# A change to a kernel

A Trainium2 kernel in Tile. Each change is traced through the code before it is run; then its result is given, and at the end why.

## The inputs

From the reference program:

~~~python
kernel_name = 'mk_gps_d1_gnn_r16_367c94'
~~~

The reference program's inputs, by name, type and shape:

~~~text
x: float32 [6250, 256]
src: int32 [100000]
dst: int32 [100000]
edge_weight: float32 [100000]
L0_gnn_W: float32 [256, 256]
L0_gnn_b: float32 [256]
L0_gnn_gamma: float32 [256]
L0_gnn_beta: float32 [256]
L0_mix_Wq: float32 [256, 256]
L0_mix_Wkv: float32 [512, 256]
L0_mix_Wproj: float32 [256, 256]
L0_mix_bproj: float32 [256]
L0_ffn_gate_w: float32 [256, 16]
L0_ffn_gate_b: float32 [16]
L0_ffn_w1: float32 [16, 256, 512]
L0_ffn_b1: float32 [16, 512]
L0_ffn_w2: float32 [16, 512, 256]
L0_ffn_b2: float32 [16, 256]
L0_ffn_gamma: float32 [256]
L0_ffn_beta: float32 [256]
~~~

## The kernel

This version passes the check below. Parts that the changes do not touch are left out, as marked.

~~~python
import heapq
from contextlib import ExitStack
import concourse.bass as bass
import concourse.tile as tile
from concourse import mybir
from concourse._compat import with_exitstack
from concourse.bass import IndirectOffsetOnAxis
from concourse.masks import make_identity
F32 = mybir.dt.float32
BF = mybir.dt.bfloat16
I32 = mybir.dt.int32
I16 = mybir.dt.int16
AF = mybir.ActivationFunctionType
OP = mybir.AluOpType
AX = mybir.AxisListType
P = 128
N = 6250
D = 256
NT = (N + P - 1) // P
NFULL = N // P
GRP = 4
NG = (NT + GRP - 1) // GRP
HEAD = 32
EPS = 1e-5
E_ALL = 100000
EP = 125
EC = E_ALL // EP
BLK = 256
NB = (E_ALL + NT * (BLK - 1)) // BLK
NCOL = NB * BLK // P
DEGC = 8
NE = 16
F = 512
FJ = F // P
KB = (2 * N + NE * (BLK - 1)) // BLK
WROW = 2 * F + FJ * D + FJ + D
def rows(t):
    return min(P, N - t * P)
def bucket(nc, pool, psum, key, n_buckets, n_blocks, pos, blk_of, ones, before):
    v = nc.vector
    p, n = key.shape
    cnt = pool.tile([p, n_buckets], F32, name="cnt")
    one_b = pool.tile([p, n], BF, name="one_b")
    v.memset(one_b, 1.0)
    v.memset(pos, 1.0)
    for t in range(n_buckets):
        hit = pool.tile([p, n], BF, name="hit", bufs=3)
        v.tensor_scalar(hit, key, float(t), None, op0=OP.is_equal, op1=OP.add,
                        accum_out=cnt[:, t:t + 1])
    tot = psum.tile([p, 64], F32, name="tot")
    nc.tensor.matmul(tot[:, :n_buckets], ones[:p, :p], cnt, start=True, stop=True)
    pre = psum.tile([p, 64], F32, name="pre")
    nc.tensor.matmul(pre[:, :n_buckets], before[:p, :p], cnt, start=True, stop=True)
    nblk_i = pool.tile([p, n_buckets], I32, name="nblk_i")
    v.tensor_scalar(nblk_i, tot[:, :n_buckets], float(BLK - 1), None, op0=OP.add)
    v.tensor_scalar(nblk_i, nblk_i, 8, None, op0=OP.logical_shift_right)
    nblk = pool.tile([p, n_buckets], F32, name="nblk")
    v.tensor_copy(nblk, nblk_i)
    first = pool.tile([p, n_buckets], F32, name="first")
    v.tensor_tensor_scan(first, ones[:p, :n_buckets], nblk, 0.0, op0=OP.mult, op1=OP.add)
    v.tensor_sub(first, first, nblk)
    base = pool.tile([p, n_buckets], F32, name="base")
    v.scalar_tensor_tensor(base, first, float(BLK), pre[:, :n_buckets], op0=OP.mult, op1=OP.add)
    for t in range(n_buckets):
        hit = pool.tile([p, n], BF, name="hit", bufs=3)
        v.tensor_scalar(hit, key, float(t), None, op0=OP.is_equal)
        run = pool.tile([p, n], F32, name="run", bufs=2)
        v.tensor_tensor_scan(run, one_b, hit, base[:, t:t + 1], op0=OP.mult, op1=OP.add)
        v.copy_predicated(pos, hit.bitcast(I16), run)
    iota_b = pool.tile([p, n_blocks], F32, name="iota_b")
# ... lines 71 to 75 left out
CPR = 8
EW = CPR * P
ER = (E_ALL + EW - 1) // EW
NCH = (E_ALL + P - 1) // P
NCA = ER * CPR
PADC = E_ALL - (ER - 1) * EW
NWIN = NCH // CPR + 2
HI = P // 16
HB = 168
NB3 = 2 * D
LAG = 6
PHASES = (8, 12, 16, 20, 24, 28, 32, 36, 40, 46, NT)
CUT = 36
AFTER = PHASES.index(CUT) + 1
FIRST, USUAL = 2 * PHASES[AFTER] + 5, 2 * NT + 16
MOST = P
RES = 24
WA = 2 * F
def group_of(c):
    return (c + CPR // 2) // CPR
def load_rows(eng, t, a):
    n = (ER - 2) * EW
    eng.dma_start(t[:ER - 2, :], a[:n].rearrange("(p c) -> p c", p=ER - 2))
    eng.dma_start(t[ER - 2:ER - 1, :], a[n:n + EW].rearrange("(p c) -> p c", p=1))
    eng.dma_start(t[ER - 1:ER, :PADC], a[n + EW:].rearrange("(p c) -> p c", p=1))
def columns(nc, pool, ident, rows_e, o):
    for h in range(2):
        tp = pool.tile([P, CPR // 2, ER], F32, name="tpe", bufs=2)
        for j in range(CPR // 2):
            c0 = (h * CPR // 2 + j) * P
            nc.tensor.transpose(tp[:, j, :], rows_e[:, c0:c0 + P], ident[:ER, :ER])
        nc.scalar.copy(o.rearrange("e (p j) -> e j p", j=CPR)[:, h * CPR // 2:(h + 1) * CPR // 2, :], tp)
class Weave:
    def __init__(self):
        self.steps, self.count = [], 0
    def add(self, at, piece):
        heapq.heappush(self.steps, (at, self.count, piece))
        self.count += 1
    def run(self, slot):
        while self.steps and self.steps[0][0] <= slot:
            at, n, piece = heapq.heappop(self.steps)
            wait = next(piece, None)
            if wait is not None:
                heapq.heappush(self.steps, (slot + wait, n, piece))
@with_exitstack
def gps_layer(ctx: ExitStack, tc: tile.TileContext, x, src, dst, ew, **rest):
    nc = tc.nc
    v = nc.vector
    top = ctx.enter_context(tc.tile_pool(name="top", bufs=1))
    X = top.tile([P, NT, D], F32, name="X")
    rows3 = top.tile([P, 3, EW], F32, name="rows3")
    loc_e, src_e, ew_e = rows3[:ER, 0, :], rows3[:ER, 1, :].bitcast(I32), rows3[:ER, 2, :]
    ident = top.tile([P, P], F32, name="ident")
    loc_t = top.tile([P, NCA], F32, name="loc_t")
    w_t = top.tile([P, NCA], F32, name="w_t")
    flag = top.tile([1, 1], I32, name="flag")
    with tc.tile_pool(name="chk", bufs=1) as cp, \
            tc.tile_pool(name="chk_ps", bufs=1, space=bass.MemoryType.PSUM) as cps, by_hand(tc):
        dst_e = cp.tile([ER, EW], I32, name="dst_e")
# ... lines 135 to 144 left out
        lo = cp.tile([ER, CPR], F32, name="lo")
# ... lines 146 to 148 left out
        one = cp.tile([ER, 1], F32, name="one")
        v.memset(one, 1.0)
        scratch = cp.tile([ER, 1], F32, name="scratch")
# ... lines 152 to 157 left out
        ends = cp.tile([ER, 2], F32, name="ends")
        v.tensor_reduce(ends[:, 0:1], loc_e, axis=AX.X, op=OP.max)
        v.tensor_reduce(ends[:, 1:2], loc_e, axis=AX.X, op=OP.min)
        outside = cp.tile([ER, 2], F32, name="outside")
        v.tensor_scalar(outside[:, 0:1], ends[:, 0:1], float(P), None, op0=OP.is_ge)
        v.tensor_scalar(outside[:, 1:2], ends[:, 1:2], 0.0, None, op0=OP.is_lt)
        n_out = cps.tile([1, 2], F32, name="n_out")
        nc.tensor.matmul(n_out, one, outside, start=True, stop=True)
        tot = cp.tile([1, 1], F32, name="tot")
# ... lines 167 to 174 left out
def by_hand(tc):
    return tc.manual_schedule(engines={mybir.EngineType.PE, mybir.EngineType.DVE, mybir.EngineType.Activation,
                                       mybir.EngineType.SP})
@with_exitstack
def windowed_layer(ctx: ExitStack, tc: tile.TileContext, X, rows3, ident, loc_t, w_t, W, b, gamma, beta, wqT, wkvT, wprojT, bproj,
# ... lines 180 to 184 left out
    def bcast(ap, n):
        return bass.AP(tensor=ap.tensor, offset=ap.offset, ap=[[0, P], [1, n]])
    keep = ctx.enter_context(tc.tile_pool(name="w_keep", bufs=1))
    dram = ctx.enter_context(tc.tile_pool(name="w_dram", bufs=1, space=bass.MemoryType.DRAM))
    hs = dram.tile([N, D], F32, name="w_hs")
    xslots = dram.tile([(MOST + 1) * P, D], F32, name="w_xslots")
    yslots = dram.tile([(MOST + 1) * P, D], F32, name="w_yslots")
    hand = ctx.enter_context(ExitStack())
    hand.enter_context(by_hand(tc))
    def one(shape, name, dt=F32):
        return keep.tile(shape, dt, name=name)
# ... lines 196 to 212 left out
    before = one([P, P], "before")
# ... lines 214 to 231 left out
    def constants():
        v.memset(ones, 1.0)
        v.tensor_scalar(before, iota_row, iota_p, None, op0=OP.is_gt)
        v.tensor_scalar(tok, tok, float(N), 64.0, op0=OP.is_ge, op1=OP.mult)
        v.memset(eps_t, EPS)
        v.memset(mv1[:, NFULL, :], 1.0)
        v.memset(mv2, 1.0)
        v.memset(logits[:, NFULL, :], 0.0)
        v.memset(usual, 1.0)
        v.memset(ones3, 1.0)
    def stats(pool, mv, src_tile):
        r = src_tile.shape[0]
        st = pool.tile([P, 6], F32, name="bnst", bufs=4)
        v.bn_stats(st[:r], src_tile)
        v.bn_aggr(mv, st[:r])
    def inv_std(pool, rs, var):
        sd = pool.tile([P, rs.shape[1]], F32, name="sd", bufs=2)
        p = rs.shape[0]
        act(sd[:p], var, AF.Sqrt, bias=eps_t[:p], scale=1.0)
        v.reciprocal(rs, sd[:p])
    def minus_mean(nm, mv, rs):
        v.scalar_tensor_tensor(nm, mv[:, :, 0], -1.0, rs, op0=OP.mult, op1=OP.mult)
    msg = ctx.enter_context(ExitStack())
    wp = msg.enter_context(tc.tile_pool(name="w_wts", bufs=1))
    def weight(ap, n, name, home=None):
        w = wp.tile([P, 2, n], F32, name=name) if home is None else home
        nc.sync.dma_start(w, ap.rearrange("(k p) n -> p k n", p=P))
        return w
    early = wp.tile([P, 2 * WROW], F32, name="early")
    used = [0]
    def part(*shape):
        n = 1
        for d in shape:
            n *= d
        a = early[:, used[0]:used[0] + n]
        used[0] += n
        if len(shape) == 2:
            a = a.rearrange("p (a b) -> p a b", a=shape[0])
        return a
# ... lines 271 to 277 left out
    par = wp.tile([P, 2, D], F32, name="par")
    for i, a in enumerate((gamma, beta)):
        nc.sync.dma_start(par[:, i, :], bcast(a, D))
    gb = wp.tile([P, NE], F32, name="gb")
    nc.sync.dma_start(gb, bcast(gate_b, NE))
    def fill(a, first, end):
        zero = zero_b.bitcast(F32)
        for s in range(first, end, 8):
            q = min(8, end - s)
            nc.sync.dma_start(a[s * P:(s + q) * P, :].rearrange("(p q) c -> p q c", q=q),
                              zero[:, None, :].to_broadcast([P, q, D]))
            yield 8
    SOON = 88
    for _ in fill(xslots, 0, SOON):
        pass
    with tc.tile_pool(name="deg", bufs=1) as sp, \
            tc.tile_pool(name="deg_ps", bufs=1, space=bass.MemoryType.PSUM) as sps:
        spread = sp.tile([16, 8, P], F32, name="spread")
# ... lines 296 to 298 left out
        rowf = sp.tile([1, NB3], F32, name="rowf")
        nc.scalar.dma_start(rowf[:, :D], b.rearrange("(p c) -> p c", p=1))
        nc.scalar.dma_start(rowf[:, D:2 * D], bproj.rearrange("(p c) -> p c", p=1))
        row3 = sp.tile([1, 3, NB3], BF, name="row3")
        loc_i = sp.tile([P, NCA], I16, name="loc_i")
        v.tensor_copy(loc_i, loc_t)
        lo_i = sp.tile([P, NCA], I16, name="lo_i")
        hi_i = sp.tile([P, NCA], I16, name="hi_i")
        v.tensor_scalar(lo_i, loc_i, 15, None, op0=OP.bitwise_and)
        v.tensor_scalar(hi_i, loc_i, 4, None, op0=OP.logical_shift_right)
        lo_b = sp.tile([P, NCA], BF, name="lo_b")
        hi_b = sp.tile([P, NCA], BF, name="hi_b")
        v.tensor_copy(lo_b, lo_i)
        v.tensor_copy(hi_b, hi_i)
        def thirds(o, a):
            left = sp.tile([P, NCA], F32, name="left", bufs=2)[:a.shape[0], :a.shape[1]]
            v.tensor_copy(o[:, 0, :], a)
            v.tensor_sub(left, a, o[:, 0, :])
            v.tensor_copy(o[:, 1, :], left)
            v.tensor_sub(left, left, o[:, 1, :])
            v.tensor_copy(o[:, 2, :], left)
        w3 = sp.tile([P, 3, NCA], BF, name="w3")
        thirds(w3, w_t)
        SA = 32
        sums_ = sp.tile([P, SA], F32, name="sums_")
        minus = sp.tile([P, SA], F32, name="minus")
        squares = sp.tile([P, SA], F32, name="squares")
        def two_sums():
            for t0 in range(0, SA, 8):
                for t in range(t0, t0 + 8):
                    act(sp.tile([P, D], F32, name="unread", bufs=2), X[:, t, :], AF.Identity,
                        accum_out=sums_[:, t:t + 1])
                act(minus[:, t0:t0 + 8], sums_[:, t0:t0 + 8], AF.Identity, scale=-1.0 / D)
                for t in range(t0, t0 + 8):
                    act(sp.tile([P, D], F32, name="unread", bufs=2), X[:, t, :], AF.Square,
                        bias=minus[:, t:t + 1], accum_out=squares[:, t:t + 1])
        deg = sps.tile([16, 3, 512], F32, name="deg")
        for i in range(3):
            nc.tensor.matmul(deg[:, i, :3 * HB], zero_b[:, :16], zero_b[:, :3 * HB], start=True, stop=False)
        C = NCA // 4
        c0 = 0
        for n in (C // 2, C // 2, C, C, C):
            lo1 = sp.tile([P, 16, C], BF, name="lo1", bufs=2)
            for i in range(16):
                v.tensor_scalar(lo1[:, i, :n], lo_b[:, c0:c0 + n], float(i), None, op0=OP.is_equal)
            hw = sp.tile([P, HI, 3, C], BF, name="hw", bufs=2)
# ... lines 345 to 358 left out
            if c0 == 0:
                sf = sp.tile([ER, EW], F32, name="sf")
# ... lines 361 to 370 left out
        for t in range(SA, NT):
            r = rows(t)
            halves[t] = sp.tile([P, 6], F32, name="bnst", bufs=4)
# ... lines 374 to 379 left out
        deg16 = sp.tile([16, 3, HB], F32, name="deg16")
# ... lines 381 to 385 left out
        dps = sps.tile([P, NT], F32, name="dps")
# ... lines 387 to 389 left out
        sdeg = sp.tile([P, NT], F32, name="sdeg")
# ... lines 391 to 394 left out
    sums = msg.enter_context(tc.tile_pool(name="w_sums", bufs=1))
    Q = sums.tile([P, NT, D], F32, name="Q")
    TG = 7
# ... lines 398 to 410 left out
    mp = msg.enter_context(tc.tile_pool(name="w_msg", bufs=4))
    aps = msg.enter_context(tc.tile_pool(name="acc_ps", bufs=2, space=bass.MemoryType.PSUM))
    ps = msg.enter_context(tc.tile_pool(name="mix_ps", bufs=6, space=bass.MemoryType.PSUM))
    def bank(name):
        return ps.tile([P, 512], F32, name=name, tag="bank")
    def transposes(dst_ps, src_tile):
        r = src_tile.shape[0]
        for k in range(2):
            nc.tensor.transpose(dst_ps[:, k, :r], src_tile[:, k * P:(k + 1) * P], ident[:r, :r])
    v.tensor_scalar(par, par, 0.5, None, op0=OP.mult)
# ... lines 421 to 424 left out
    XA = 5
# ... lines 426 to 429 left out
    M = wp.tile([P, 2, D], F32, name="M")
    ksum = wp.tile([P, D], F32, name="ksum")
    kx = []
    def attend(t):
# ... lines 434 to 439 left out
        xnT = mp.tile([P, 2, P], F32, name="xnT", bufs=2)
# ... lines 441 to 445 left out
        e = mp.tile([P, 2, D], F32, name="two_a", bufs=2)
        pos = mp.tile([P, 2, D], F32, name="two_b", bufs=2)
        act(e[:r].rearrange("p a c -> p (a c)"), kq[:r], AF.Exp)
        act(pos[:r].rearrange("p a c -> p (a c)"), kq[:r], AF.Relu)
        kf = mp.tile([P, D], F32, name="row", bufs=3)
# ... lines 451 to 457 left out
    def context():
# ... lines 459 to 462 left out
        kxT = mp.tile([P, 2, D], F32, name="two_b", bufs=2)
# ... lines 464 to 488 left out
    def add_bias(a, o):
        r, n = a.shape
        nc.tensor.matmul(a, ones3[:, :r], bias3[:, o:o + n], start=False, stop=True)
    RING = 8
    hTs = [wp.tile([P, F], F32, name=f"hT{j}") for j in range(2)]
    ring = [wp.tile([P, D], F32, name=f"agg{j}") for j in range(RING)]
    def agg(t):
        return hTs[t // 2][:, t % 2 * D:(t % 2 + 1) * D] if t < 4 else ring[(t - 4) % RING]
    begun, summed, read = set(), set(), set()
    def own_term(t):
        r = rows(t)
        nc.sync.dma_start(agg(t)[:r], hs[t * P:t * P + r, :])
        yield 4
        nc.scalar.mul(agg(t)[:r], agg(t)[:r], dinv[:r, t:t + 1])
        begun.add(t)
    def residual(ts_):
        n, t0, t1 = len(ts_), ts_[0], ts_[-1] + 1
        R = [rows(t) for t in ts_]
        r0 = R[0]
        assert R == n * [r0]
        mv = mp.tile([P, n, 2], F32, name="mv", bufs=3)
        rs = mp.tile([P, n], F32, name="rs", bufs=3)
        v.memset(mv, 1.0)
        def two(name, bufs):
            return mp.tile([P, 2, D], F32, name=name, bufs=bufs)[:, :n, :]
        def turned(sources, name, bufs):
            tp = bank("tp").rearrange("p (k c) -> p k c", k=2)
            for i in range(n):
                for k in range(2):
                    nc.tensor.transpose(tp[:, k, i * P:i * P + r0], sources[i][:, k * P:(k + 1) * P], ident[:r0, :r0])
            o = mp.tile([P, 2, 2 * P], F32, name=name, bufs=bufs)
            w = (n - 1) * P + r0
            nc.scalar.copy(o[:, :, :w], tp[:, :, :w])
            return o
# ... lines 523 to 529 left out
        den = mp.tile([P, 16], F32, name="den", bufs=2)[:r0, :8 * n]
# ... lines 531 to 578 left out
        for i, t in enumerate(ts_):
            y.append(mp.tile([P, D], F32, name="row", bufs=3))
# ... lines 581 to 589 left out
    def state(name):
        s = {"fill": one([P, NE], f"fill_{name}"), "had": one([P, NE], f"had_{name}"),
             "open": one([P, NE], f"open_{name}"), "next": one([P, 1], f"next_{name}"),
             "queue": one([P, 1], f"queue_{name}"), "code": one([P, 1], f"code_{name}"),
             "last": one([P, 1], f"last_{name}"),
             "rows": one([1, 2, P], f"rows_{name}", I32)}
        for a in ("fill", "had", "open", "next", "queue", "code", "last"):
            v.memset(s[a], 0.0)
        return s
    s = state("s")
    def top2(a, b):
# ... lines 601 to 604 left out
        key = mp.tile([P, n, 2], F32, name="key", bufs=1)
        best = mp.tile([P, n, 2], F32, name="best", bufs=1)
        hit = mp.tile(full, F32, name="top_hit", bufs=1)
# ... lines 608 to 620 left out
    def small(name, n=NE, dt=F32):
        return mp.tile([P, n], dt, name=name, bufs=1)
    def listed(ps_row, lo, hi, closed):
        code = mp.tile([1, P], I32, name="code_i", bufs=1)[:, lo:hi]
        v.tensor_tensor(code, ps_row[0:1, lo:hi], iota_row[0:1, lo:hi], op=OP.add)
        v.tensor_scalar(s["rows"][:, 1, lo:hi], code, 8, None, op0=OP.logical_shift_right)
        v.tensor_scalar(s["rows"][:, 1, lo:hi], s["rows"][:, 1, lo:hi], float(NE - 1), float(P), op0=OP.min, op1=OP.mult)
        v.tensor_scalar(code, code, 255, None, op0=OP.bitwise_and)
        if not closed:
            past = small("past", P)[0:1, lo:hi]
            v.tensor_scalar(past, iota_row[0:1, lo:hi], s["queue"][0:1, :], 256.0, op0=OP.is_ge, op1=OP.mult)
            v.tensor_tensor(code, code, past, op=OP.add)
        v.tensor_scalar(s["rows"][:, 0, lo:hi], code, float(MOST), float(P), op0=OP.min, op1=OP.mult)
    def route(a, b, lo, hi, fresh, part, flush):
        n2 = 2 * (b - a)
        big = [P, NE, n2]
        def each(c):
            return c[:, :, None].to_broadcast(big)
        key = (yield from top2(a, b)).rearrange("p t k -> p (t k)")
        hits = mp.tile(big, BF, name="hits", bufs=1)
# ... lines 641 to 644 left out
        run = mp.tile(big, F32, name="run", bufs=1)
# ... lines 646 to 666 left out
        some = small("some")
        v.tensor_scalar(some, left_i, 0.0, None, op0=OP.is_gt)
        new = small("new")
        v.tensor_tensor(new, whole, some, op=OP.add)
# ... lines 671 to 711 left out
        if not fresh:
            over = mp.tile(big, F32, name="over", bufs=1)
# ... lines 714 to 723 left out
        begin = mp.tile([P, NE, 2], F32, name="begin", bufs=1)[:, :, :m]
        d = mp.tile([P, NE * 2 + 1], F32, name="d", bufs=1)[:, :NE * m + 1]
        d2 = d[:, 1:].rearrange("p (e i) -> p e i", i=m)
        v.tensor_copy(begin[:, :, 0], start)
        v.tensor_copy(d[:, 0:1], s["last"])
# ... lines 729 to 738 left out
        add = small("add", 1)
        v.tensor_reduce(add, step, axis=AX.X, op=OP.add)
# ... lines 741 to 750 left out
        if not flush:
# ... lines 752 to 756 left out
            v.tensor_copy(s["last"], d[:, NE * m:])
# ... lines 758 to 762 left out
            v.tensor_tensor(s["open"], s["open"], first, op=OP.add)
    def scatter(n, a, b, ahead, kind, each):
        places = {}
        def norm(t):
            places[t] = homes[kind].take()
            r = rows(t)
            act(places[t]()[:r], X[:r, t, :], AF.Identity, bias=nm2[:r, t:t + 1], scale=rs2[:r, t:t + 1])
        first = len(homes[kind].free) if kind == "got" else 4
        for t in range(a, min(b, a + first)):
            norm(t)
            yield 1
        yield ahead - min(b - a, first)
        for t in range(a, b):
            r = rows(t)
            y = places[t]()
            for k in range(2):
                i = nc.gpsimd.indirect_dma_start(
                    out=xslots, out_offset=IndirectOffsetOnAxis(ap=slot_i[:r, t, k:k + 1], axis=0),
                    in_=y[:r], in_offset=None).ins
                for m in range(n + 1):
                    tc.declare_no_dep(i, group=f"tokens_{m}", reason="every token has slots of its own")
                tc.declare_no_dep(i, group="loads", reason="blocks that are read are full")
                tc.add_to_no_dep_group(f"tokens_{n}", i)
                if k == 0:
                    yield each
            homes[kind].give(places[t])
            if t + first < b:
                norm(t + first)
            yield each
    def token_weights(a, b):
        ex = mp.tile([P, NT], F32, name="ex", bufs=1)[:, a:b]
        act(ex, w12[:, a:b, 1], AF.Exp)
        yield 2
        v.tensor_scalar(w12[:, a:b, 1], ex, 1.0, None, op0=OP.add)
        v.reciprocal(w12[:, a:b, 0], w12[:, a:b, 1])
        v.tensor_mul(w12[:, a:b, 1], ex, w12[:, a:b, 0])
    loaded = {}
    issued = [None]
    def sync(to, source):
        issued[0] = nc.sync.dma_start(to, source).ins
        return issued[0]
    stores = {}
    def expert(n, j, homes, bank, gap):
        def row(i):
            if not loaded.get(i):
                _, regs = nc.values_load_multi_w_load_instructions(
                    s["rows"][0:1, i, j:min(j // 8 * 8 + 8, ends[j])], engines=[mybir.EngineType.SP],
                    min_val=0, max_val=(MOST if i == 0 else NE - 1) * P,
                    skip_runtime_bounds_check_because="bounded by a minimum where it is computed")
                loaded[i] = list(regs)
            return loaded[i].pop(0)
        at, slots = row(1), row(0)
# ... lines 815 to 860 left out
        if n is not None:
            tc.declare_no_dep(i, group="stores", reason="every block has rows of its own", keep=[before_it])
            tc.add_to_no_dep_group("stores", i)
            stores[j] = i
            if j >= FIRST:
                tc.declare_no_dep(i, group="gathers", reason="later blocks hold no token of the first tiles")
                tc.add_to_no_dep_group("late", i)
        homes["y"].give(y_)
    def combine(ts_, homes, pool, last):
        n = len(ts_)
        mv = pool.tile([P, n, 2], F32, name="mv", bufs=3)
        rs = pool.tile([P, n], F32, name="rs", bufs=3)
        v.memset(mv, 1.0)
        both = pool.tile([P, 2, D], F32, name="xn2", bufs=3)
        got, ys = {}, []
        for i, t in enumerate(ts_):
            r = rows(t)
            for k in range(2):
                got[i, k] = homes["got"].take()
                g = nc.gpsimd.indirect_dma_start(
                    out=got[i, k]()[:r], out_offset=None, in_=yslots,
                    in_offset=IndirectOffsetOnAxis(ap=slot_i[:r, t, k:k + 1], axis=0)).ins
                if t < CUT and FIRST - 1 in stores:
                    tc.declare_no_dep(g, group="late", reason="later blocks hold no token of the first tiles")
                    tc.add_manual_dep(g, stores[FIRST - 1].name, mybir.DependencyInfo(mybir.DependencyClass.Sync, mybir.DependencyReason.DATA), reason="the last of their blocks")
                    tc.add_to_no_dep_group("gathers", g)
            y = both[:, i, :]
            act(y[:r], X[:r, t, :], AF.Identity, bias=nm2[:r, t:t + 1], scale=rs2[:r, t:t + 1])
            ys.append(y)
            yield 1
        yield 4
        for i, t in enumerate(ts_):
            r, y = rows(t), ys[i]
            for k in range(2):
                v.scalar_tensor_tensor(y[:r], got[i, k]()[:r], w12[:r, t, k:k + 1], y[:r], op0=OP.mult, op1=OP.add)
                homes["got"].give(got[i, k])
            stats(pool, mv[:r, i, :], y[:r])
            yield 2
        inv_std(pool, rs, mv[:, :, 1])
        yield 1
        for i, t in enumerate(ts_):
            r, y = rows(t), ys[i]
            v.scalar_tensor_tensor(y[:r], y[:r], mv[:r, i, 0:1], last[:r, 0, :], op0=OP.subtract, op1=OP.mult)
            v.scalar_tensor_tensor(y[:r], y[:r], rs[:r, i:i + 1], last[:r, 1, :], op0=OP.mult, op1=OP.add)
            o = pool.tile([P, D], F32, name="row", bufs=3)
            v.tensor_add(o[:r], y[:r], X[:r, t, :])
            sync(out[t * P:t * P + r, :], o[:r])
            yield 2
    class Places:
        def __init__(self, *places):
            self.free = list(places)
        def take(self):
            for i, (tiles, get) in enumerate(self.free):
                if read.issuperset(tiles):
                    place = self.free.pop(i)
                    return Place(place)
            raise AssertionError(f"no place {slot} {[list(a[0]) for a in self.free]} {sorted(read)}")
        def give(self, place):
            self.free.append(place.place)
    class Place:
        def __init__(self, place):
            self.place = place
        def __call__(self):
            return self.place[1]()
    def spare(t, n=1):
        return range(t, t + n), lambda: Q[:, t:t + n, :].rearrange("p t c -> p (t c)")
    homes = {"token": Places(*[spare(t) for t in range(4)]),
             "x": Places(*[spare(t) for t in (4, 5, 6)]),
             "xT": Places(spare(7), spare(8)),
             "hT": Places(*[((), lambda j=j: hTs[j]) for j in range(2)]),
             "y": Places(spare(13), spare(34)),
             "w": Places(((), lambda: early[:, :WROW]), ((), lambda: early[:, WROW:]), spare(14, 10), spare(24, 10)),
             "got": Places(*[spare(t) for t in range(35, NT)])}
    weave = Weave()
    PRE = 14
    at = -PRE
    for t in range(NT):
        weave.add(int(at), attend(t))
        at += 2.3 if at < 0 else 3.6
    at = int(at) + 6
    weave.add(at, context())
    at += 12
    fill_at = 4
    for a, first in (yslots, 0), (xslots, SOON):
        weave.add(fill_at, fill(a, first, MOST + 1))
        fill_at += 8 * ((MOST + 8 - first) // 8)
    summed_at = {}
    def sum_from(t):
        weave.add(max(16 * t - 4, summed_at.get(t - RING, -4) + 1 if t >= 4 + RING else -4), own_term(t))
    for t in range(4 + RING):
        sum_from(t)
    block, ends, scattered = 0, {}, 0
    a = lo = 0
    for n, b in enumerate(PHASES):
        flush = b == NT
        for t0 in range(a, b, 2):
            t1 = min(b, t0 + 2)
            at = max(at, min(NCH, 16 * t1 + 4) + LAG + 3)
            weave.add(at, residual(range(t0, t1)))
            last_at = at
            for t in range(t0, t1):
                summed_at[t] = at + 3
                if t + RING < NT and t >= 4:
                    sum_from(t + RING)
            at += 10
        hi = USUAL if flush else 2 * b - (9 if n < AFTER else -1 if n == AFTER else 4)
        ready = max(last_at + RES, scattered - 2)
        weave.add(ready, route(a, b, lo, hi, n == 0, n == AFTER, flush))
        if flush or n == AFTER:
            weave.add(ready + 6, token_weights(*((CUT, NT) if flush else (0, CUT))))
        slow = 0 if flush else 1
        weave.add(ready + 2, scatter(n, a, b, 9, "token" if slow else "got", slow))
        scattered = ready + 11 + 2 * (b - a) * slow
        ready += 14 + (2 * (b - a) * slow)
        for j in range(lo, hi):
            ends[j] = hi
            block = max(block + (7 if n <= AFTER else 4), ready)
            weave.add(block, expert(n, j, homes, bank, (4, 3) if n < 3 else (5, 4)))
            if j == FIRST - 1:
                ready_a = block + 18
        lo, a = hi, b
    last = par
    def load_last():
        nc.sync.dma_start(last[:, 0, :], bcast(f_gamma, D))
        nc.sync.dma_start(last[:, 1, :], bcast(f_beta, D))
        return
        yield
    weave.add(last_at + RES, load_last())
    at = max(ready_a, last_at + RES)
    for t0 in range(0, NT, 2):
        if t0 == CUT:
            at = max(at, block + 18)
        weave.add(at, combine(range(t0, min(NT, t0 + 2)), homes, mp, last))
        at += 5
    hrow = rows3.rearrange("p a (i d) -> p (a i) d", d=D)
    NROW = 3 * EW // D
    hrows, hots, accs = {}, {}, {}
    slot = -PRE
    while slot < NCH + LAG or weave.steps:
        for t in range(NT * (slot + PRE) // PRE, NT * (slot + PRE + 1) // PRE if slot < 0 else 0):
            table(t)
        c = slot
        if 0 <= c < NCH:
            hrows[c] = hrow[:, c % NROW, :]
            nc.gpsimd.indirect_dma_start(
                out=hrows[c], out_offset=None, in_=hs,
                in_offset=IndirectOffsetOnAxis(ap=src_t[:, c:c + 1], axis=0))
            hots[c] = mp.tile([P, P], F32, name="hot", bufs=LAG + 2)
# ... lines 1009 to 1011 left out
        if 0 <= c < NCH:
# ... lines 1013 to 1015 left out
            if begin:
                accs[g] = aps.tile([P, D], F32, name="acc")
            nc.tensor.matmul(accs[g], hots.pop(c), hrows.pop(c), start=begin, stop=end)
            if end:
                acc = accs.pop(g)
                t = (g - 1) // 2
                parts = [(t, 0, P)] if g % 2 else [(t, P // 2, P), (t + 1, 0, P // 2)]
                for t, p0, p1 in parts:
                    p1 = min(p1, rows(t)) if 0 <= t < NT else 0
                    if p1 > p0:
                        assert t in begun and t not in summed, (slot, t, summed_at)
                        v.scalar_tensor_tensor(agg(t)[p0:p1], acc[p0:p1, :], dinv[p0:p1, t:t + 1], agg(t)[p0:p1],
                                               op0=OP.mult, op1=OP.add)
        weave.run(slot)
# ... lines 1030 to 1035 left out
    with tc.If(again), ExitStack() as tail:
        tail.enter_context(by_hand(tc))
        mp = tail.enter_context(tc.tile_pool(name="w_again", bufs=2))
        ps = tail.enter_context(tc.tile_pool(name="w_again_ps", bufs=8, space=bass.MemoryType.PSUM))
        last = mp.tile([P, 2, D], F32, name="last", bufs=1)
        nc.sync.dma_start(last[:, 0, :], bcast(f_gamma, D))
        nc.sync.dma_start(last[:, 1, :], bcast(f_beta, D))
        def places(n, size, name):
            tiles = [mp.tile([P, size], F32, name=f"{name}{j}", bufs=1) for j in range(n)]
            return Places(*[((), lambda t=t: t) for t in tiles])
        homes = {"x": places(4, D, "x"), "xT": places(2, D, "xT"), "hT": places(2, F, "hT"),
                 "y": places(2, D, "y"), "w": places(4, WROW, "w"), "got": places(8, D, "got")}
        weave = Weave()
        block = 0
        loaded.clear()
        stores.clear()
        row = bank("row")
        nc.tensor.matmul(row[0:1, :P], s["code"], ident, start=True, stop=True)
        listed(row, 0, MOST, True)
        for j in range(MOST):
            ends[j] = MOST
# ... lines 1057 to 1062 left out
        slot = 0
# ... lines 1064 to 1067 left out
def general_layer(ctx: ExitStack, tc: tile.TileContext, X, src, dst, ew, W, b, gamma, beta, wqT, wkvT,
# ... lines 1069 to 1071 left out
    def bcast(ap, n):
        return bass.AP(tensor=ap.tensor, offset=ap.offset, ap=[[0, P], [1, n]])
    keep = ctx.enter_context(tc.tile_pool(name="keep", bufs=1))
    dram = ctx.enter_context(tc.tile_pool(name="dram", bufs=1, space=bass.MemoryType.DRAM))
    hs = dram.tile([N, D], F32, name="hs")
    slots = dram.tile([P * NCOL, 3], I32, name="slots")
    xslots = dram.tile([KB * BLK, D], F32, name="xslots")
    yslots = dram.tile([KB * BLK, D], F32, name="yslots")
    ident = keep.tile([P, P], F32, name="ident")
    make_identity(nc, ident)
    iota_row = keep.tile([P, P], F32, name="iota_row")
    nc.gpsimd.iota(iota_row, pattern=[[1, P]], base=0, channel_multiplier=0,
                   allow_small_or_imprecise_dtypes=True)
    iota_p = keep.tile([P, 1], F32, name="iota_p")
    nc.gpsimd.iota(iota_p, pattern=[[0, 1]], base=0, channel_multiplier=1,
                   allow_small_or_imprecise_dtypes=True)
    ones = keep.tile([P, P], F32, name="ones")
    v.memset(ones, 1.0)
    before = keep.tile([P, P], F32, name="before")
    v.tensor_scalar(before, iota_row, iota_p, None, op0=OP.is_gt)
    eps_t = keep.tile([P, 1], F32, name="eps_t")
    v.memset(eps_t, EPS)
    heads = keep.tile([P, P], F32, name="heads")
# ... lines 1095 to 1097 left out
    dinv = keep.tile([P, NT], F32, name="dinv")
    tile_off = keep.tile([P, NB], I32, name="tile_off")
    mv1 = keep.tile([P, NT, 2], F32, name="mv1")
    v.memset(mv1, 1.0)
    rs1 = keep.tile([P, NT], F32, name="rs1")
    logits = keep.tile([P, NT, NE], F32, name="logits")
    v.memset(logits, 0.0)
    w12 = keep.tile([P, NT, 2], F32, name="w12")
    slot_i = keep.tile([P, NT, 2], I32, name="slot_i")
    wrow_i = keep.tile([P, KB], I32, name="wrow_i")
    last = keep.tile([P, 2, D], F32, name="last")
    AGG = keep.tile([P, NT, D], F32, name="AGG")
    v.memset(AGG[:, NFULL, :], 0.0)
    def stats(pool, mv, src_tile):
        r = src_tile.shape[0]
        st = pool.tile([P, 6], F32, name="bnst", bufs=4)
        v.bn_stats(st[:r], src_tile)
        v.bn_aggr(mv, st[:r])
    def inv_std(pool, rs, var):
        sd = pool.tile([P, rs.shape[1]], F32, name="sd", bufs=2)
        p = rs.shape[0]
        nc.scalar.activation(sd[:p], var, AF.Sqrt, bias=eps_t[:p], scale=1.0)
        v.reciprocal(rs, sd[:p])
    def normalise(dst_tile, src_tile, mv, rs):
        v.tensor_scalar(dst_tile, src_tile, mv[:, 0:1], rs, op0=OP.subtract, op1=OP.mult)
    edge = ctx.enter_context(ExitStack())
    epool = edge.enter_context(tc.tile_pool(name="edge", bufs=1, side="right"))
    pack = epool.tile([EP, EC, 3], I32, name="pack")
    packf = pack.bitcast(F32)
    addr = epool.tile([EP, EC], I32, name="addr")
    with tc.tile_pool(name="sort", bufs=1) as sp, \
            tc.tile_pool(name="sort_ps", bufs=1, space=bass.MemoryType.PSUM) as sps:
        dst_i = sp.tile([EP, EC], I32, name="dst_i")
        src_i = sp.tile([EP, EC], I32, name="src_i")
        ew_t = sp.tile([EP, EC], F32, name="ew_t")
# ... lines 1133 to 1135 left out
        empty = sp.tile([P, NCOL * 3], I32, name="empty")
# ... lines 1137 to 1143 left out
        tid_i = sp.tile([EP, EC], I32, name="tid_i")
        v.tensor_scalar(tid_i, dst_i, 7, None, op0=OP.logical_shift_right)
        tid = sp.tile([EP, EC], BF, name="tid")
        v.tensor_copy(tid, tid_i)
        loc_i = sp.tile([EP, EC], I32, name="loc_i")
# ... lines 1149 to 1152 left out
        pos = sp.tile([EP, EC], F32, name="pos")
        blk_of = sp.tile([EP, NB], F32, name="blk_of")
        bucket(nc, sp, sps, tid, NT, NB, pos, blk_of, ones, before)
        v.tensor_scalar(tile_off[:EP], blk_of, float(D), None, op0=OP.mult)
        pos_i = sp.tile([EP, EC], I32, name="pos_i")
# ... lines 1158 to 1168 left out
        deg = sps.tile([P, 64], F32, name="deg")
        for c0 in range(0, EC, DEGC):
            loc = sp.tile([EP, DEGC, P], F32, name="loc", bufs=2)
            v.tensor_tensor(loc, packf[:, c0:c0 + DEGC, 1:2].to_broadcast([EP, DEGC, P]),
                            iota_row[:EP, None, :].to_broadcast([EP, DEGC, P]), op=OP.is_equal)
            wt = sp.tile([EP, DEGC, NT], F32, name="wt", bufs=2)
# ... lines 1175 to 1181 left out
        sdeg = sp.tile([P, NT], F32, name="sdeg")
# ... lines 1183 to 1188 left out
    apool = attn.enter_context(tc.tile_pool(name="attn", bufs=1))
    qT = apool.tile([P, 2, N], F32, name="qT")
    with tc.tile_pool(name="proj", bufs=2) as wp, \
            tc.tile_pool(name="proj_ps", bufs=2, space=bass.MemoryType.PSUM) as ps, \
            tc.tile_pool(name="ctx_ps", bufs=1, space=bass.MemoryType.PSUM) as cps:
        def weight(ap, n, name):
            w = wp.tile([P, 2, n], F32, name=name, bufs=1)
            nc.scalar.dma_start(w, ap.rearrange("(k p) n -> p k n", p=P))
            return w
# ... lines 1198 to 1201 left out
        for i in range(2):
            va = wp.tile([P, 2, P + 1], F32, name=f"vaug{i}", bufs=1)
            v.memset(va[:, :, P:], 1.0)
            vaug.append(va)
        ctx_ps = [cps.tile([P, 512], F32, name=f"ctx{j}") for j in range(2)]
        def elu1(dst_tile, src_ps, shape, name):
            r, n = src_ps.shape
            e = wp.tile(shape, F32, name=name, bufs=1)
            v.tensor_scalar(e[:r, :n], src_ps, 0.0, None, op0=OP.min)
            nc.scalar.activation(e[:r, :n], e[:r, :n], AF.Exp)
            v.scalar_tensor_tensor(dst_tile, src_ps, 0.0, e[:r, :n], op0=OP.max, op1=OP.add)
        for g in range(NG):
            t0, t1 = g * GRP, min(NT, (g + 1) * GRP)
            n = min(N, t1 * P) - t0 * P
            xnT = wp.tile([P, 2, GRP * P], F32, name="xnT", bufs=1)
            for t in range(t0, t1):
                r, o = rows(t), (t - t0) * P
                xn = wp.tile([P, D], F32, name="xn", bufs=1)
                normalise(xn[:r], X[:r, t, :], mv1[:r, t, :], rs1[:r, t:t + 1])
                tp = ps.tile([P, 2, P], F32, name="tp")
# ... lines 1222 to 1224 left out
                kv = ps.tile([P, 2 * D], F32, name="kv")
# ... lines 1226 to 1230 left out
                kf = wp.tile([P, D], F32, name="kf", bufs=1)
                elu1(kf[:r], kv[:r, :D], [P, 512], "qe")
                hp = ps.tile([P, 512], F32, name="qh")
# ... lines 1234 to 1240 left out
            for j in range(2):
                qp = ps.tile([P, 512], F32, name="qh")
# ... lines 1243 to 1256 left out
        for g in range(NG):
            n0, n1 = g * 512, min(N, (g + 1) * 512)
            n = n1 - n0
            for j in range(2):
                num = ps.tile([P, 512], F32, name="kv")
                nc.tensor.matmul(num[:, :n], ctx_bd[:, j, :], qT[:, j, n0:n1], start=True, stop=True)
                den = ps.tile([P, 512], F32, name="qh")
                nc.tensor.matmul(den[:, :n], sum_bd[:, j, :], qT[:, j, n0:n1], start=True, stop=True)
                inv = wp.tile([P, 512], F32, name="qe", bufs=1)
# ... lines 1266 to 1269 left out
    with tc.tile_pool(name="msg", bufs=4) as mp, \
            tc.tile_pool(name="msg_ps", bufs=4, space=bass.MemoryType.PSUM) as ps:
        es = mp.tile([P, NCOL, 3], I32, name="es", bufs=1)
# ... lines 1273 to 1276 left out
        for k in range(NB):
# ... lines 1278 to 1283 left out
            part = ps.tile([P, D], F32, name="part")
            for u in range(2):
                c = 2 * k + u
                hrow = mp.tile([P, D], F32, name="hrow", bufs=8)
# ... lines 1288 to 1290 left out
                hot = mp.tile([P, P], F32, name="hot")
# ... lines 1292 to 1296 left out
    with tc.tile_pool(name="res", bufs=3) as ep, \
            tc.tile_pool(name="res_ps", bufs=2, space=bass.MemoryType.PSUM) as ps:
        par = ep.tile([P, 4, D], F32, name="par", bufs=1)
        for i, a in enumerate((b, gamma, beta, bproj)):
            nc.scalar.dma_start(par[:, i, :], bcast(a, D))
        gb = ep.tile([P, NE], F32, name="gb", bufs=1)
        nc.scalar.dma_start(gb, bcast(gate_b, NE))
        wproj_sb = ep.tile([P, 2, D], F32, name="wproj_sb", bufs=1)
        nc.scalar.dma_start(wproj_sb, wprojT.rearrange("(k p) n -> p k n", p=P))
        gw = ep.tile([P, 2, NE], F32, name="gw", bufs=1)
        nc.scalar.dma_start(gw, gate_w.rearrange("(k p) n -> p k n", p=P))
        RG = 7
        for t0 in range(0, NT, RG):
            ts_ = range(t0, t0 + RG)
            mv = ep.tile([P, RG, 2], F32, name="mv", bufs=2)
            rs = ep.tile([P, RG], F32, name="rs", bufs=2)
# ... lines 1313 to 1320 left out
            mv2 = ep.tile([P, RG, 2], F32, name="mv2", bufs=2)
            rs2 = ep.tile([P, RG], F32, name="rs2", bufs=2)
            v.memset(mv2, 1.0)
            for t in ts_:
# ... lines 1325 to 1329 left out
                xn = ep.tile([P, D], F32, name="xn")
# ... lines 1331 to 1333 left out
                mix = ps.tile([P, D], F32, name="mix")
# ... lines 1335 to 1337 left out
                m = ep.tile([P, D], F32, name="m")
# ... lines 1339 to 1344 left out
            for t in ts_:
                r, i = rows(t), t - t0
                normalise(AGG[:r, t, :], X[:r, t, :], mv2[:r, i, :], rs2[:r, i:i + 1])
                tp = ps.tile([P, 2, P], F32, name="tp")
                for k in range(2):
                    nc.tensor.transpose(tp[:, k, :r], AGG[:r, t, k * P:(k + 1) * P], ident[:r, :r])
                yT = ep.tile([P, 2, P], F32, name="yT")
                nc.scalar.copy(yT[:, :, :r], tp[:, :, :r])
                gl = ps.tile([P, NE], F32, name="gl")
# ... lines 1354 to 1357 left out
    with tc.tile_pool(name="gate", bufs=1) as gp, \
            tc.tile_pool(name="gate_ps", bufs=1, space=bass.MemoryType.PSUM) as gps:
        full = [P, NT, NE]
        ie = iota_row[:, None, :NE].to_broadcast(full)
        key = gp.tile([P, NT, 2], F32, name="key")
        top = gp.tile([P, NT, 2], F32, name="top")
        hit = gp.tile(full, F32, name="top_hit")
# ... lines 1365 to 1373 left out
        ex = gp.tile([P, NT], F32, name="ex")
        nc.scalar.activation(ex, w12[:, :, 1], AF.Exp)
        den = gp.tile([P, NT], F32, name="den")
# ... lines 1377 to 1379 left out
        tok = gp.tile([P, NT], F32, name="tok")
# ... lines 1381 to 1383 left out
        keyb = gp.tile([P, 2 * NT], BF, name="keyb")
        v.tensor_tensor(keyb.rearrange("p (t k) -> p t k", k=2), key,
                        tok[:, :, None].to_broadcast([P, NT, 2]), op=OP.add)
        pos = gp.tile([P, 2 * NT], F32, name="kpos")
        blk_of = gp.tile([P, KB], F32, name="kblk")
        bucket(nc, gp, gps, keyb, NE, KB, pos, blk_of, ones, before)
        v.tensor_scalar(slot_i.rearrange("p t k -> p (t k)"), pos, -1.0, None, op0=OP.add)
        v.tensor_scalar(wrow_i, blk_of, float(P), iota_p, op0=OP.mult, op1=OP.add)
# ... lines 1392 to 1399 left out
    with tc.tile_pool(name="ffn", bufs=2) as fp, \
            tc.tile_pool(name="ffn_ps", bufs=2, space=bass.MemoryType.PSUM) as ps:
        for k in range(KB):
            wt = fp.tile([P, WROW], F32, name="wt", bufs=3)
# ... lines 1404 to 1410 left out
            xs = fp.tile([P, 2, D], F32, name="xs", bufs=3)
            nc.sync.dma_start(xs, xslots[k * BLK:(k + 1) * BLK, :].rearrange("(u p) c -> p u c", p=P))
            tp = ps.tile([P, 2, BLK], F32, name="tp")
# ... lines 1414 to 1416 left out
            xT = fp.tile([P, 2, BLK], F32, name="xT")
            v.tensor_copy(xT, tp)
            hT = fp.tile([P, FJ, BLK], F32, name="hT")
            for j in range(FJ):
                hp = ps.tile([P, BLK], F32, name="hp")
# ... lines 1422 to 1425 left out
            y = fp.tile([P, 2, D], F32, name="y")
            for u in range(2):
                yp = ps.tile([P, D], F32, name="yp")
# ... lines 1429 to 1433 left out
    with tc.tile_pool(name="fin", bufs=3) as fp:
        RG = 7
        for t0 in range(0, NT, RG):
            mv = fp.tile([P, RG, 2], F32, name="mv", bufs=2)
            rs = fp.tile([P, RG], F32, name="rs", bufs=2)
            v.memset(mv, 1.0)
            for t in range(t0, t0 + RG):
                r = rows(t)
                y = AGG[:r, t, :]
                for k in range(2):
                    part = fp.tile([P, D], F32, name="part", bufs=6)
# ... lines 1445 to 1450 left out
            for t in range(t0, t0 + RG):
# ... lines 1452 to 1456 left out
                o = fp.tile([P, D], F32, name="o")
                v.tensor_add(o[:r], y, X[:r, t, :])
                nc.sync.dma_start(out[t * P:t * P + r, :], o[:r])
def kernel(**inputs):
# ... lines 1461 to 1481 left out
    for name, val in given.items():
        val = np.ascontiguousarray(val)
        arrays[f"in_{name}"] = val
        args[name] = nc.dram_tensor(f"in_{name}", val.shape, mybir.dt.from_np(val.dtype),
                                    kind="ExternalInput").ap()
    args["out"] = nc.dram_tensor("out_dram", (N, D), F32, kind="ExternalOutput").ap()
# ... lines 1488 to 1492 left out
~~~

## The check

Each version is built for the chip and then run in the instruction-level simulator with its race detector on. The run must end, and the outputs must be finite and agree with the reference within bounds. A version can fail by a data race, a semaphore race, a deadlock, NaN or inf, wrong values, a read of memory that it has not written, or a refusal by the build. The simulator fills memory that was never written with NaN and refuses most reads of bytes that still belong to an earlier tile. Tile gives a tile its slot at its first write; tiles of one tag take their slots in the order in which the code first writes them, while other ready work may be reordered; a deadlock over slots is found when the kernel is built.

## Change 1, to the kernel above

~~~diff
--- before.py
+++ after.py
@@ -84,8 +84,8 @@
 HB = 168
 NB3 = 2 * D
 LAG = 6
-PHASES = (8, 12, 16, 20, 24, 28, 32, 36, 40, 46, NT)
-CUT = 36
+PHASES = (8, 12, 16, 20, 24, 28, 32, 36, 40, 44, 46, NT)
+CUT = 32
 AFTER = PHASES.index(CUT) + 1
 FIRST, USUAL = 2 * PHASES[AFTER] + 5, 2 * NT + 16
 MOST = P
@@ -868,10 +868,11 @@
         homes["y"].give(y_)
     def combine(ts_, homes, pool, last):
         n = len(ts_)
-        mv = pool.tile([P, n, 2], F32, name="mv", bufs=3)
-        rs = pool.tile([P, n], F32, name="rs", bufs=3)
+        mv = pool.tile([P, n, 2], F32, name="both_mv", bufs=3)
+        rs = pool.tile([P, n], F32, name="both_rs", bufs=3)
         v.memset(mv, 1.0)
-        both = pool.tile([P, 2, D], F32, name="xn2", bufs=3)
+        home = homes["both"].take()
+        both = home().rearrange("p (i c) -> p i c", i=2)
         got, ys = {}, []
         for i, t in enumerate(ts_):
             r = rows(t)
@@ -902,10 +903,13 @@
             r, y = rows(t), ys[i]
             v.scalar_tensor_tensor(y[:r], y[:r], mv[:r, i, 0:1], last[:r, 0, :], op0=OP.subtract, op1=OP.mult)
             v.scalar_tensor_tensor(y[:r], y[:r], rs[:r, i:i + 1], last[:r, 1, :], op0=OP.mult, op1=OP.add)
-            o = pool.tile([P, D], F32, name="row", bufs=3)
-            v.tensor_add(o[:r], y[:r], X[:r, t, :])
-            sync(out[t * P:t * P + r, :], o[:r])
+            v.tensor_add(y[:r], y[:r], X[:r, t, :])
+            sync(out[t * P:t * P + r, :], y[:r])
+            if i == n - 1:
+                homes["both"].give(home)
             yield 2
+    hrow = rows3.rearrange("p a (i d) -> p (a i) d", d=D)
+    NROW = 3 * EW // D
     class Places:
         def __init__(self, *places):
             self.free = list(places)
@@ -930,6 +934,8 @@
              "hT": Places(*[((), lambda j=j: hTs[j]) for j in range(2)]),
              "y": Places(spare(13), spare(34)),
              "w": Places(((), lambda: early[:, :WROW]), ((), lambda: early[:, WROW:]), spare(14, 10), spare(24, 10)),
+             "both": Places(*[(("rows",), lambda j=j: hrow[:, 2 * j:2 * j + 2, :].rearrange("p i c -> p (i c)"))
+                              for j in range(NROW // 2)]),
              "got": Places(*[spare(t) for t in range(35, NT)])}
     weave = Weave()
     PRE = 14
@@ -949,7 +955,7 @@
         weave.add(max(16 * t - 4, summed_at.get(t - RING, -4) + 1 if t >= 4 + RING else -4), own_term(t))
     for t in range(4 + RING):
         sum_from(t)
-    block, ends, scattered = 0, {}, 0
+    block, ends, scattered = 0.0, {}, 0
     a = lo = 0
     for n, b in enumerate(PHASES):
         flush = b == NT
@@ -963,37 +969,36 @@
                 if t + RING < NT and t >= 4:
                     sum_from(t + RING)
             at += 10
-        hi = USUAL if flush else 2 * b - (9 if n < AFTER else -1 if n == AFTER else 4)
+        hi = USUAL if flush else 2 * b - (9 if n < AFTER else 0 if n == AFTER else 3 if n == AFTER + 1 else 4)
         ready = max(last_at + RES, scattered - 2)
         weave.add(ready, route(a, b, lo, hi, n == 0, n == AFTER, flush))
         if flush or n == AFTER:
             weave.add(ready + 6, token_weights(*((CUT, NT) if flush else (0, CUT))))
         slow = 0 if flush else 1
-        weave.add(ready + 2, scatter(n, a, b, 9, "token" if slow else "got", slow))
+        weave.add(ready + 2, scatter(n, a, b, 9, "token", slow))
         scattered = ready + 11 + 2 * (b - a) * slow
         ready += 14 + (2 * (b - a) * slow)
         for j in range(lo, hi):
             ends[j] = hi
-            block = max(block + (7 if n <= AFTER else 4), ready)
-            weave.add(block, expert(n, j, homes, bank, (4, 3) if n < 3 else (5, 4)))
+            block = max(block + (6.5 if n <= AFTER else 6 if not flush else 4), ready)
+            weave.add(int(block), expert(n, j, homes, bank, (4, 3) if n < 3 else (5, 4)))
             if j == FIRST - 1:
-                ready_a = block + 18
+                ready_a = int(block) + 18
         lo, a = hi, b
-    last = par
+    last = Q[:, 9:11, :]
     def load_last():
+        assert read.issuperset((9, 10))
         nc.sync.dma_start(last[:, 0, :], bcast(f_gamma, D))
         nc.sync.dma_start(last[:, 1, :], bcast(f_beta, D))
         return
         yield
-    weave.add(last_at + RES, load_last())
-    at = max(ready_a, last_at + RES)
+    weave.add(ready_a - 4, load_last())
+    at = max(ready_a, NCH + LAG + 1)
     for t0 in range(0, NT, 2):
         if t0 == CUT:
-            at = max(at, block + 18)
+            at = max(at, int(block) + 18)
         weave.add(at, combine(range(t0, min(NT, t0 + 2)), homes, mp, last))
         at += 5
-    hrow = rows3.rearrange("p a (i d) -> p (a i) d", d=D)
-    NROW = 3 * EW // D
     hrows, hots, accs = {}, {}, {}
     slot = -PRE
     while slot < NCH + LAG or weave.steps:
@@ -1026,6 +1031,8 @@
                         assert t in begun and t not in summed, (slot, t, summed_at)
                         v.scalar_tensor_tensor(agg(t)[p0:p1], acc[p0:p1, :], dinv[p0:p1, t:t + 1], agg(t)[p0:p1],
                                                op0=OP.mult, op1=OP.add)
+            if c == NCH - 1:
+                read.add("rows")
         weave.run(slot)
         slot += 1
     v.tensor_scalar(usual_i, usual, 0.0, None, op0=OP.is_equal)
@@ -1044,7 +1051,7 @@
             tiles = [mp.tile([P, size], F32, name=f"{name}{j}", bufs=1) for j in range(n)]
             return Places(*[((), lambda t=t: t) for t in tiles])
         homes = {"x": places(4, D, "x"), "xT": places(2, D, "xT"), "hT": places(2, F, "hT"),
-                 "y": places(2, D, "y"), "w": places(4, WROW, "w"), "got": places(8, D, "got")}
+                 "y": places(2, D, "y"), "w": places(4, WROW, "w"), "got": places(8, D, "got"), "both": places(4, 2 * D, "both")}
         weave = Weave()
         block = 0
         loaded.clear()
~~~

### Trace

1. The hunks in order.
- `PHASES` gains 44, `CUT` goes from 36 to 32. This moves `AFTER`, `FIRST`, `hi` and the `declare_no_dep` groups on `yslots`.
- `combine`: tags `mv`, `rs` become `both_mv`, `both_rs`; `both` comes from `homes["both"]` instead of tag `xn2`.
- `combine` tail: the add is in place, `y` is stored directly, `home` is given back; `hrow`, `NROW` move up.
- `homes["both"]`: slices of `rows3`, keyed on `"rows"`.
- `block` becomes a float.
- Phase loop: new `hi`, the flush scatter uses `"token"`, new block spacing; `last` moves from `par` to `Q[:, 9:11, :]`; `load_last` and the combines are retimed.
- Main loop: `read.add("rows")`.
- Tail: `places(4, 2 * D, "both")`.

2. Constants. N = 6250 gives NT = 49, and NCH = 782. `PHASES.index(32)` = 6, so AFTER = 7, `PHASES[7]` = 36, FIRST = 77 (before: AFTER 8, FIRST 85). USUAL = 114.
New `hi` for n = 0 to 11: 7, 15, 23, 31, 39, 47, 55, 72, 77, 84, 88, 114. FIRST = 77 equals `hi` of n = 8. Before: 81 at n = 8, then 88 at n = 9, so FIRST = 85 lay inside n = 9. The width `hi - lo` at n = AFTER is 17, against 81 − 63 = 18 before; the flush keeps 88 to 114.

3. Do blocks from FIRST on hold tokens of tiles below CUT? At n = AFTER the tokens routed are 36 × 256, or 72 full blocks, and closing 16 partial blocks needs more places. The margin is `+ 5` over 2b in both versions. Blocks listed at n = AFTER now number 2b rather than 2b + 1. The queue logic and the flag `usual` are in the left-out lines of `route`, so this cannot be settled; the `tc.If(again)` tail exists as a second path over all MOST blocks.

4. Is the `both` slice in range? NROW = 3 × 1024 / 256 = 12, so six places, j = 0 to 5, rows 0–1 up to 10–11, 512 floats each. The rearrange to `i=2` gives [P, 2, 256], the old shape. These are views of the one tile `rows3`, which keeps its name and its dependency tracking.

5. Who writes `both` before it is read? `act(y[:r], X[:r, t, :], ...)` writes rows `:r`; every later read is `y[:r]`. For t = 48, r = 106, n = 1, and only i = 0 is touched. No unwritten byte is read. All operands are fp32 in SBUF starting at partition 0, so the two-input Vector ops start in the same quadrant.

6. Is `"rows"` in `read` at the first take? The line sits inside the second `if 0 <= c < NCH:`. The loop runs to `NCH + LAG`, which implies that the left-out lines shift c by LAG there. Then c = 781 at slot 787; unshifted it would be slot 781. The first combine is at no earlier than 782 + 6 + 1 = 789, after both. The last matmul reading `hrows` is traced before it, so the `act` write follows as a tracked write-after-read.

7. Do six places suffice? A combine at T takes at T. Its yields up to the give are 1, 1, 4, 2, 2, 1, 2: gathers at T and T+1, sums at T+6 and T+8, `inv_std` at T+10, stores at T+11 and T+13, `give` at T+13. With spacing 5 at most three are held. The same count applies to `both_mv`, bufs 3: the fourth memset is at T+15, after the last read of `mv` at T+13. The store from `y` is traced before the give, so a later `act` into that place is ordered behind the DMA read.

8. Timing of the residuals. The start is `at` = −14; seven steps of 2.3 reach 2.1, 42 steps of 3.6 reach 153.3, then 159, then 171. For t1 = 2, 4, 6, 8 the residuals sit at 171, 181, 191, 201, and later at 211 to 251 for t1 = 10 to 14 and on until 16·t1 + 13 takes over at t1 = 16 (269). Correction: t1 = 10, 12, 14 give 211, 221, 237. `last_at` per phase: 201, 221, 269, 333, 397, 461, 525, 589, 653, 717, 749; t1 = 48 gives 781, t1 = 49 gives 791.

9. Block times. Final `ready` = first ready + 14 + 2(b − a), at the flush only + 14: n = 0: 255; n = 1: first ready max(245, 250) = 250, final 272; then 315, 379, 443, 507, 571, 635, 699, 763; n = 10: 791; flush: 829.
At 6.5 spacing: j = 0–6 run 255 to 294, j = 7–14 to 346, j = 15–22 to 398, j = 23–30 to 450, j = 31–38 to 502, j = 39–46 from 508.5 to 554, j = 47–54 from 571 to 616.5, j = 55–71 from 635 to 739. At 6: j = 72–76 from 745 to 769, so `ready_a` = 787. Then j = 77–83 to 811, j = 84–87 to 835, and at 4 the flush blocks run to 939.

10. `load_last` at 783: tiles 9 and 10 had their residuals at 211 and 221, so the assert holds. Q tiles 9 and 10 belong to no home: token 0–3, x 4–6, xT 7–8, y 13 and 34, w 14–33, got 35–48. The two DMAs fill all 128 partitions before the first read at 800.

11. Are `"got"` places free at 789? Each combine takes four at T and T+1 and gives two at T+6 and two at T+8. At T+6 the earlier combine has the lower heap count and gives first; the peak is six to eight. Tiles 35–47 had residuals by 781, with `read` updated in left-out lines; tiles 35–45 alone make eleven places.

12. New overlap: the combines now start at 789, before residual t = 48 (791) and the flush route (815); earlier they began at 815 or later. This explains the separate tags and the move off `par`, which the residual may still read. Tag `sd` (bufs 2) is written and read inside one call, and `bnst` likewise. `w12[:, 0:32]` is written at 619 onward. Combines for t < 32 read only `slot_i`, `nm2`, `rs2` columns already routed. They run from 789 to 864; t0 = 32 waits for 957, and `token_weights(32, 49)` runs at 821.

13. Gathers against stores. `stores[76]` must exist at 789 for the no-dep path; block 76 starts at 769, and the offset is 18 or more as before. Stores below 77 are tracked or covered by the manual dependency; stores from 77 are exempt both ways. An actual overlap occurs only if the fact left open in step 3 is false.

14. Flush scatter with `"token"`: `first` = 4, three tiles, three takes at 817–819. The n = 10 scatter starts at 775, with two tiles given back by about 788. The n = 9 scatter starts at 743 and ends by about 760, and `scattered - 2` = 758 lies below 773. All four places are free each time.

15. Expert homes at spacing 6.5 and 6 lie between the old 7 and 4, with the same gap (5, 4); n < 3 uses (4, 3) at 6.5 instead of 7. The hold times are in left-out lines. Place tiles 24–33 enter `"w"` by data slot, unchanged.

16. Space: `xn2` may drop 6 KiB in `w_msg`; the new tags add a few bytes. The tail gains 8 KiB and loses up to 9 KiB of `xn2` and `row`, unless that pool shared them. The total cannot be formed.

17. Weighing. No printed line leads to a certain fault. The riskiest new access is the write into `rows3` through `both`, closed by `at = max(ready_a, NCH + LAG + 1)` together with `read.add("rows")`. The open risk is the shifted FIRST and `hi` against the no-dep gathers, which could race or give wrong values; a failed `take` at build ranks next. The forecast is a pass.

Verdict before the run: it passes the check (chance of passing: 62 in 100).

### Result

The version passed the check. It also gave the right result on a Trainium2 chip.

## Why change 1 passed

A near version deadlocked:

~~~text
DeadlockException: Deadlock detected!
Tile mv_13708 (needed by I-13710, InstMemset from kernel.py::873) is waiting for a slot of tag 'mv' (without tag= or offset=, a tile's tag is its name) of pool 'w_msg' (bufs=3); all of that tag's slots are held by mv_13526, mv_13561, mv_13628.
If the tiles on a line above must be live at the same time, raise bufs= for their tag or give some of them another tag.
  line 1496, in kernel: with tile.TileContext(nc) as tc:
~~~

From that version to this one:

~~~diff
--- before.py
+++ after.py
@@ -869,6 +869,6 @@
     def combine(ts_, homes, pool, last):
         n = len(ts_)
-        mv = pool.tile([P, n, 2], F32, name="mv", bufs=3)
-        rs = pool.tile([P, n], F32, name="rs", bufs=3)
+        mv = pool.tile([P, n, 2], F32, name="both_mv", bufs=3)
+        rs = pool.tile([P, n], F32, name="both_rs", bufs=3)
         v.memset(mv, 1.0)
         home = homes["both"].take()
@@ -904,7 +904,6 @@
             v.scalar_tensor_tensor(y[:r], y[:r], mv[:r, i, 0:1], last[:r, 0, :], op0=OP.subtract, op1=OP.mult)
             v.scalar_tensor_tensor(y[:r], y[:r], rs[:r, i:i + 1], last[:r, 1, :], op0=OP.mult, op1=OP.add)
-            o = pool.tile([P, D], F32, name="row", bufs=3)
-            v.tensor_add(o[:r], y[:r], X[:r, t, :])
-            sync(out[t * P:t * P + r, :], o[:r])
+            v.tensor_add(y[:r], y[:r], X[:r, t, :])
+            sync(out[t * P:t * P + r, :], y[:r])
             if i == n - 1:
                 homes["both"].give(home)
~~~

The weakest place was the retimed start `at = max(ready_a, NCH + LAG + 1)` = 789. `combine` now overlaps the residuals begun at 781 and 791, and both allocate from pool `w_msg`.

In the near version both used the name `mv` with `bufs=3`. The message states the rule: without `tag=` or `offset=`, a tile's tag is its name, so the two functions share three slots. A combine begun at T holds its `mv` from `v.memset(mv, 1.0)` at T to the read `mv[:r, i, 0:1]` at T+13. At spacing 5, three combines fill the tag by themselves, so a live residual tile is one too many. The memset I-13710 of mv_13708, in `combine`, waited on mv_13526, mv_13561 and mv_13628, whose owners the message does not name. At any combine's memset at most two earlier combines still have reads of `mv` to come, so at least one holder is not a combine's tile, and `residual` is the only other printed user of that name in `w_msg`. Their last readers are likely traced after that memset on VectorE, which `by_hand(tc)` with its `tc.manual_schedule` holds to the written order. The build found the deadlock, so no program existed.

`name="both_mv"` keeps it right: only `combine` uses that tag, and the fourth memset at T+15 follows the read at T+13. The same diff also renames `rs` and drops the `row` tile from `combine`; the message names only tag `mv`, and no run shown separates those two edits. The original kernel shared `mv` safely because its combines began no earlier than `last_at + RES` = 815, 24 slots after the last residual began.

The trace in hindsight. Steps 7 and 12 decided it: three slots suffice for `both_mv`, and the overlap with residuals needs separate tags or a larger `bufs`. Step 17 named the `rows3` write as riskiest and left this out.

Step 8's "takes over at t1 = 16" is false: it takes over at t1 = 14 (237 against 231), as its own correction shows; that correction also replaces the false "211 to 251" with 211, 221 and 237. Step 12's "written at 619 onward" is false: `token_weights` writes only `ex` at 619 and `w12` from 621.

Steps 3, 6, 11, 13, 15 and 16 rested on left-out lines. The pass settles the `take` calls, the assert and the space. It settles the `FIRST` doubt for these inputs only; other routings were not run.

To carry over. When a stage is retimed to start earlier, list every tile tag it shares with stages that now overlap it in the same pool. Count the tiles live at once under that tag, from first write to last use, against `bufs`.
